# A change to a kernel

A Trainium2 kernel in raw Bass. Each change is traced through the code before it is run; then its result is given, and at the end why.

## The inputs

From the reference program:

~~~python
kernel_name = 'mk_lm_tower_d1_tok_ids512_r4_c87c1f'
~~~

The reference program's inputs, by name, type and shape:

~~~text
x: int32 [2, 2048]
L0_tok_W: float32 [128, 50257]
L0_tok_b: float32 [128]
L0_attn_w_qkv: float32 [128, 384]
L0_attn_w_out: float32 [128, 128]
L0_attn_b_out: float32 [128]
L0_attn_norm_g: float32 [1, 8, 1, 1]
L0_attn_norm_b: float32 [1, 8, 1, 1]
L0_ffn_ln_g: float32 [128]
L0_ffn_ln_b: float32 [128]
L0_ffn_Wq: float32 [128, 128]
L0_ffn_Wk: float32 [128, 128]
L0_ffn_Wv: float32 [128, 128]
L0_ffn_Wo: float32 [128, 128]
L0_ffn_qn_g: float32 [64]
L0_ffn_kn_g: float32 [64]
L0_ffn_gate_W: float32 [128, 8]
L0_ffn_gate_b: float32 [8]
L0_ffn_W1: float32 [8, 128, 512]
L0_ffn_b1: float32 [8, 512]
L0_ffn_W2: float32 [8, 512, 128]
L0_ffn_b2: float32 [8, 128]
~~~

## The kernel

This version passes the check below. Parts that the changes do not touch are left out, as marked.

~~~python
from contextlib import ExitStack
import numpy as np
import concourse.bass as bass
from concourse import mybir
F32 = mybir.dt.float32
F16 = mybir.dt.float16
I32 = mybir.dt.int32
ALU = mybir.AluOpType
ACT = mybir.ActivationFunctionType
AX = mybir.AxisListType.X
P = 128
B, N, D = 2, 2048, 128
NT = N // P
T = B * NT
HA, DA = 8, 16
HS, DS = 2, 64
E, FF = 8, 512
FT = FF // P
NQ = N // 512
CH = 512
LN_EPS = 1e-5
DOT_EPS = 1e-8 * D
L2_EPS = 1e-12
NEG = -60000.0
WS = 64.0
VW = 2 * DS + 1
XW = 2 * DA + 2
C_ID, C_U, C_L, C_LAST, C_ROW, C_HEAD, C_INV, C_POS = 0, 128, 256, 384, 512, 516, 524, 540
C_END = C_POS + NT * D
R_TB, R_BO, R_GB, R_NG, R_NB = 0, 128, 256, 264, 272
R_END = 280
K_LG, K_LB, K_QG, K_KG, K_B1 = 0, 1, 2, 3, 4
K_END = K_B1 + E * FT
def tower(nc, ids, emb_rows, consts, consts16, rows, cols, w_qkv, w_out, w_sm, w_o, w_gate, w12_rows, b2, out):
    with ExitStack() as ctx:
        def sb(name, shape, dt=F32):
            return ctx.enter_context(nc.sbuf_tensor(name, shape, dt))
        def sem(name):
            return ctx.enter_context(nc.semaphore(name))
        cst = sb("cst", [P, C_END])
        c16 = sb("c16", [P, K16 * P], F16)
        row = sb("row", [P, R_END])
        col = sb("col", [P, K_END])
        idx = sb("idx", [P, T], I32)
        wqkv = sb("wqkv", [P, 3, D])
        wout = sb("wout", [P, D])
        wsm = sb("wsm", [P, 3 * D])
        wo = sb("wo", [P, D])
        wgate = sb("wgate", [P, E])
        b2s = sb("b2s", [4 * E, 4 * D])
        mhalf = sb("mhalf", [P, 16])
        qkg8 = sb("qkg8", [P, 1])
        eps = sb("eps", [P, 10])
        ln_eps, l2_eps = eps[:, 0:2], eps[:, 2:10]
        credit = sb("credit", [P, 16])
        h_all = sb("h_all", [P, T, D])
        kh = sb("kh", [P, B * N], F16)
        kl = sb("kl", [P, B * N], F16)
        qh = sb("qh", [P, B * N], F16)
        ql = sb("ql", [P, B * N], F16)
        v16 = sb("v16", [P, T, HS, VW], F16)
        y2 = sb("y2", [P, B * N])
        yhi = y2[:, 0:B * N // 2].bitcast(F16)
        ylo = y2[:, B * N // 2:].bitcast(F16)
        arena = sb("arena", [P, 2 * E * FF])
        w12 = arena[:].bitcast(F16).rearrange("p (w z d) -> p w z d", z=2, d=D)
        ident = cst[:, C_ID:C_ID + P]
# ... lines 68 to 72 left out
        minus16, onehot = c16[:, 0:P], c16[:, P:2 * P]
# ... lines 74 to 78 left out
        def early(*dims):
            n = int(np.prod(dims))
            piece = room[:, taken[0]:taken[0] + n]
            taken[0] += n
            assert taken[0] <= 8448
            names_ = "abcd"[:len(dims)]
            return piece if len(dims) == 1 else piece.rearrange(
                f"p ({' '.join(names_)}) -> p {' '.join(names_)}", **dict(zip(names_[1:], dims[1:])))
# ... lines 87 to 122 left out
        def late(n, dt=F32):
            piece = room[:, later[0]:later[0] + n]
            later[0] += n
            assert later[0] <= 8448
            return piece.bitcast(F16) if dt == F16 else piece
        p32 = late(QR * CH).rearrange("p (i t) -> p i t", t=CH)
        phi = late(PR * CH // 2, F16).rearrange("p (i t) -> p i t", t=CH)
        plo = late(PR * CH // 2, F16).rearrange("p (i t) -> p i t", t=CH)
        oT, y32 = late(CH), late(CH)
        qm = late(CH, F16).rearrange("p (i t) -> p i t", t=CH)
        rl = sb("rl", [P, HS, 4])
        och = sb("och", [P, 4, D])
        gt = sb("gt", [P, 2, 4, E])
        gl = sb("gl", [P, 3, 4])
        gT = sb("gT", [4 * E, P])
        sqf = sq[:].rearrange("p b h j -> p (b h j)")
        stage = [sqf[:, 0:512], sqf[:, 512:1024]]
        scaled = [qkn[:].rearrange("p b e -> p (b e)"), qk2[:].rearrange("p b e -> p (b e)")]
        hid = cst[:, C_POS:C_POS + 4 * CH].rearrange("p (u t) -> p u t", u=4)
        hhi = sqf[:, 0:2 * CH].bitcast(F16).rearrange("p (u t) -> p u t", u=4)
        hlo = sqf[:, 2 * CH:4 * CH].bitcast(F16).rearrange("p (u t) -> p u t", u=4)
        gs = sb("gs", [P, B * NQ, 4, E])
        ps = ctx.enter_context(nc.psum_tensor("ps", [P, 8, 512], F32))
        names = """load_c load_a load_w load_s load_stage load_stage1 whigh_ready wlow_ready setup stats veps
            rstd hb_ready xn_ready xnT_ps xn0_sb xsT_sb x0_link qkT_ps qkT_sb qkv_ps qkv_sb dt_ps
            dt_sb sq_act sq_dve state_ps sgc_ready sg_ready x_ps var_ready r_ready gr_ready grmu_ready coef ao_ready aoT_ps
            aoT_sb pr_ps h1_ready attn0 attnT0_ps attnT0_sb front_link core_link direct_link pos_ready stats2
            st2_link agg2 rr_ready x2_ready x2T_ps hxT_sb qkv2_ps sqqk ss_ready rn_ready qkn_ready
            vhi_ready vlo_ready qkd_ps hi_ready lo_ready sm_ps sm_used max_link mneg mrow_ps mrow_sb s_ps
            s_used p_ready phi_dve plo_pool plo_dve pv_done o_link o_used oT_ps oT_sb y_ps yhi_ready ylo_ready
            lg_ps lg_link lg_ready eg_ready gate_ready gT_ps gT_sb b2_ps h2_ready hid_ps hid_ready hhi_ready
            hlo_even hlo_odd l2_link x_sb v_link ao_link w2_done eo_used stored"""
        S = {name: sem(name) for name in names.split()}
        GATHERED = [sem(f"gathered{c}") for c in range(NT)]
        NPIECE = 2 * E * FF // 512
        NEARLY = 13
        SUMS = [xall[i][:, :, D:].rearrange("p b (h w) -> p b h w", w=XW) for i in range(2)]
        V1 = [xall[i][:, :, 0:D] for i in range(2)]
        STAGED = ["load_stage", "load_stage1"]
        QB = [1, 6]
        RING = 4
        HBANK = [0, 1, 2, 3]
        EBANK = [4, 6]
        LAST = B * NQ - 1
        NEXP = B * NQ * E
        ds = bass.ds
        WAT = {c: [n for n in range(NEARLY) if n + 1 == c] for c in range(NT)}
        block = ctx.enter_context(nc.Block())
        @block.sync
        def _(sp):
            sp.dma_start(idx[:], ids).then_inc(S["load_c"], 16)
            sp.dma_start(row[:], rows).then_inc(S["load_a"], 16)
            sp.dma_start(cst[:, 0:C_POS + 2 * D], consts[:, 0:C_POS + 2 * D]).then_inc(S["load_a"], 16)
            sp.dma_start(wqkv[:].rearrange("p a d -> p (a d)"), w_qkv).then_inc(S["load_w"], 16)
            sp.dma_start(cst[:, C_POS + 2 * D:], consts[:, C_POS + 2 * D:]).then_inc(S["load_w"], 16)
            sp.dma_start(col[:], cols).then_inc(S["load_w"], 16)
            sp.dma_start(wout[:], w_out).then_inc(S["load_w"], 16)
            sp.dma_start(wsm[:], w_sm).then_inc(S["load_s"], 16)
            sp.dma_start(c16[:], consts16).then_inc(S["load_s"], 16)
            sp.dma_start(wo[:], w_o).then_inc(S["load_s"], 16)
            sp.dma_start(wgate[:], w_gate).then_inc(S["load_s"], 16)
            sp.dma_start(b2s[:], b2).then_inc(S["load_s"], 16)
            sp.wait_ge(S["var_ready"], 1)
            for n in range(2):
# ... lines 187 to 190 left out
            for m in range(B * NQ):
                c, b = m // B, m % B
                sp.wait_ge(S["eo_used"], (m + 1) * E * 4 + 8)
                for r in range(4):
                    t = b * N + c * CH + r * P
                    sp.dma_start(out[t:t + P, :], h_all[:, 8 * c + 2 * r + b, :]).then_inc(S["stored"], 16)
            sp.wait_ge(S["stored"], 16 * 4 * B * NQ)
        @block.gpsimd
        def _(pool):
            g = nc.gpsimd
            pool.wait_ge(S["load_c"], 16)
            def gather(t0, t1):
                for t in range(t0, t1):
                    g.indirect_dma_start(out=h_all[:, t, :], out_offset=None, in_=emb_rows,
                                         in_offset=bass.IndirectOffsetOnAxis(ap=idx[:, t:t + 1], axis=0)
                                         ).then_inc(GATHERED[t // B], 16)
# ... lines 207 to 210 left out
            gather(B, 2 * B)
            pool.wait_ge(S["setup"], 3)
            def front(c, par):
                pool.wait_ge(S["stats"], c + 1)
                g.tensor_tensor(rs[par][:], mv[par][:, :, 1], ln_eps, ALU.add).then_inc(S["veps"], 1)
                pool.wait_ge(S["veps"], c + 1)
                g.tensor_tensor(rs[par][:], rs[par][:], mhalf[:, 0:B], ALU.pow).then_inc(S["rstd"], 1)
            def out_bias(c):
                pool.wait_ge(S["xn_ready"], c + 1)
                g.tensor_tensor(h_all[:, ds(2 * c, 2), :], h_all[:, ds(2 * c, 2), :],
                                row[:, R_BO:R_BO + D].unsqueeze(1).to_broadcast([P, B, D]),
                                ALU.add).then_inc(S["hb_ready"], 1)
            def state_add(c):
                for b in range(B):
                    pool.wait_ge(S["sgc_ready"], 2 * c + b + 1)
                    g.tensor_tensor(sg[:, b], sg[:, b], sgc[:, b], ALU.add).then_inc(S["sg_ready"], 1)
            def coefs(c):
                pool.wait_ge(S["var_ready"], c + 1)
                g.tensor_tensor(sm[:, 4], sm[:, 3], mhalf[:].rearrange("p (b h) -> p b h", b=B),
                                ALU.pow).then_inc(S["r_ready"], 1)
                pool.wait_ge(S["r_ready"], c + 1)
                g.tensor_tensor(sm[:, 5], sm[:, 4], row[:, R_NG:R_NG + HA].unsqueeze(1).to_broadcast([P, B, HA]),
                                ALU.mult).then_inc(S["gr_ready"], 1)
                pool.wait_ge(S["gr_ready"], c + 1)
                g.tensor_tensor(sm[:, 6], sm[:, 5], sm[:, 0], ALU.mult).then_inc(S["grmu_ready"], 1)
                pool.wait_ge(S["grmu_ready"], c + 1)
                g.tensor_tensor(sm[:, 7], row[:, R_NB:R_NB + HA].unsqueeze(1).to_broadcast([P, B, HA]), sm[:, 6],
                                ALU.subtract).then_inc(S["coef"], 1)
            def last_coefs(b):
                n = NT + b
                pool.wait_ge(S["var_ready"], NT)
                g.tensor_tensor(sm[:, 4, b], sm[:, 3, b], mhalf[:, 0:HA], ALU.pow).then_inc(S["r_ready"], 1)
                pool.wait_ge(S["r_ready"], n)
                g.tensor_tensor(sm[:, 5, b], sm[:, 4, b], row[:, R_NG:R_NG + HA], ALU.mult).then_inc(S["gr_ready"], 1)
                pool.wait_ge(S["gr_ready"], n)
                g.tensor_tensor(sm[:, 6, b], sm[:, 5, b], sm[:, 0, b], ALU.mult).then_inc(S["grmu_ready"], 1)
                pool.wait_ge(S["grmu_ready"], n)
                g.tensor_tensor(sm[:, 7, b], row[:, R_NB:R_NB + HA], sm[:, 6, b], ALU.subtract).then_inc(S["coef"], 1)
            def weights_low(n):
                piece = w12[:, 4 * n:4 * n + 4]
                pool.wait_ge(S["whigh_ready"], n + 1)
                g.tensor_tensor(piece[:, :, 1, :], scaled[n % 2].rearrange("p (w d) -> p w d", d=D),
                                piece[:, :, 0, :], ALU.subtract).then_inc(S["wlow_ready"], 1)
            def both_norms(c):
                pool.wait_ge(S["stats2"], c + 1)
                g.tensor_tensor(rr[:, c, 1], rr[:, c, 0], mhalf[:, 0:B], ALU.pow).then_inc(S["rr_ready"], 1)
            front(0, 0)
# ... lines 258 to 264 left out
            g.memset(mpad[:], 0.0).then_inc(S["setup"], 1)
            pool.wait_ge(S["setup"], 10)
            pool.wait_ge(S["load_a"], 32)
            out_bias(0)
            out_bias(1)
# ... lines 270 to 291 left out
            def l2_factors(c):
                par = c % 2
                pool.wait_ge(S["ss_ready"], c + 1)
                g.tensor_tensor(ss[:, par, 1], ss[:, par, 0], l2_eps, ALU.add).then_inc(S["l2_link"], 1)
                pool.wait_ge(S["l2_link"], c + 1)
                g.tensor_tensor(ss[:, par, 2], ss[:, par, 1], mhalf[:, 0:8], ALU.pow).then_inc(S["rn_ready"], 1)
            both_norms(NT - 5)
# ... lines 299 to 304 left out
            coefs(NT - 2)
            l2_factors(0)
            both_norms(NT - 3)
            for c in range(NT):
                if c + 1 < NT:
                    l2_factors(c + 1)
                if c in (1, 2):
                    last_coefs(c - 1)
                if c == 3:
                    both_norms(NT - 2)
                if c == 8:
                    both_norms(NT - 1)
            def low_y(m):
                pool.wait_ge(S["yhi_ready"], m + 1)
                g.tensor_tensor(ylo[:, m * CH:(m + 1) * CH], y32, yhi[:, m * CH:(m + 1) * CH],
                                ALU.subtract).then_inc(S["ylo_ready"], 1)
            for s in range(NSTEP + LAG):
                for i in (2 * s, 2 * s + 1):
                    if s < NSTEP and on_pool(i):
                        lo = STEPS[s][2] * P
                        pool.wait_ge(S["p_ready"], copies(i))
                        if i >= PR:
                            pool.wait_ge(S["pv_done"], i - PR + 1)
                        g.tensor_tensor(plo[:, i % PR, lo:], p32[:, i % QR, lo:], phi[:, i % PR, lo:], ALU.subtract
                                        ).then_inc(S["plo_pool"], 1)
# ... lines 330 to 336 left out
        def _(act):
            a = nc.scalar
            def shifted(c, par, first=False):
                act.wait_ge(S["xnT_ps"], c + 1)
                a.copy(xnT[par].rearrange("p b t -> p (b t)"), ps[:, 0, 0:B * P]).then_inc(S["xn0_sb"], 1)
                if first:
                    act.wait_ge(S["x0_link"], 2)
                for b in range(B):
                    last = a.activation(xsT[par][:, b], ps[:, 0, b * P:(b + 1) * P], ACT.Identity, bias=x0[:, b:b + 1])
                last.then_inc(S["xsT_sb"], 1)
            def queries_keys(c, par, first=False):
                act.wait_ge(S["qkT_ps"], c + 1)
                if not first:
                    a.copy(kT[par].rearrange("p b t -> p (b t)"), ps[:, 1, B * P:])
                spread = ps[:, 1, B * P:] if first else ps[:, 1, 0:B * P]
                for z in range(4):
                    a.activation(qv[par][:, z].rearrange("p b t -> p (b t)"), spread,
                                 ACT.Copy, scale=cst[:, C_ROW + z:C_ROW + z + 1])
                a.copy(qT[par].rearrange("p b t -> p (b t)"), ps[:, 1, 0:B * P]).then_inc(S["qkT_sb"], 1)
            def rows_out(c, par, b, read=True):
                act.wait_ge(S["qkv_ps"], 2 * c + b + 1)
                if read and b == 0:
                    act.wait_ge(S["var_ready"], c - 1)
                a.copy(qk[par][:, b], ps[:, 2, 0:2 * D])
                a.copy(kv[par][:, b, :, 0:2 * DA].rearrange("p h (a e) -> p a h e", e=DA),
                       ps[:, 2, D:3 * D].rearrange("p (a h e) -> p a h e", a=2, e=DA)).then_inc(S["qkv_sb"], 1)
            def sums_out(c, cur, b, first=False, read=True):
                act.wait_ge(S["x_ps"], 2 * c + b + 1)
                if first:
                    a.copy(V1[cur][:, b], ps[:, 5 + b, 0:D])
                    a.copy(SUMS[cur][:, b, :, DA:2 * DA],
                           ps[:, 5 + b, D:D + HA * XW].rearrange("p (h w) -> p h w", w=XW)[:, :, DA:2 * DA]
                           ).then_inc(S["x_sb"], 1)
                else:
                    if read and b == 0:
                        act.wait_ge(S["ao_ready"], c - 1)
                    a.copy(xall[cur][:, b], ps[:, 5 + b, 0:D + HA * XW]).then_inc(S["x_sb"], 1)
            def ao_out(c):
                act.wait_ge(S["aoT_ps"], c + 1)
                a.copy(aoT.rearrange("p b t -> p (b t)"), ps[:, 0, B * P:]).then_inc(S["aoT_sb"], 1)
            def weights_high(n):
                act.wait_ge(S[STAGED[n % 2]], 16 * (n // 2 + 1))
                a.activation(w12[:, 4 * n:4 * n + 4, 0, :], stage[n % 2].rearrange("p (w d) -> p w d", d=D),
                             ACT.Copy, scale=WS)
                a.activation(scaled[n % 2], stage[n % 2], ACT.Copy, scale=WS).then_inc(S["whigh_ready"], 1)
            a.preload_act_table(ACT.Exp)
            shifted(0, 0, first=True)
# ... lines 384 to 421 left out
            def normed_T(c):
                act.wait_ge(S["x2T_ps"], c + 1)
                a.activation(hxT[c % 2].rearrange("p b t -> p (b t)"), ps[:, x2_bank(c), 0:B * P],
                             ACT.Identity, bias=col[:, K_LB:K_LB + 1], scale=col[:, K_LG:K_LG + 1]
                             ).then_inc(S["hxT_sb"], 1)
            def squares(c):
                q = QB[c % 2]
                act.wait_ge(S["qkv2_ps"], c + 1)
                if c:
                    act.wait_ge(S["ss_ready"], c)
                else:
                    act.wait_ge(S["wlow_ready"], NEARLY - 1)
                a.activation(qk2[:], ps[:, q:q + B, 0:2 * D], ACT.Square).then_inc(S["sqqk"], 1)
                a.copy(v16[:, 2 * c:2 * c + B, :, 0:DS],
                       ps[:, q:q + B, 2 * D:3 * D].rearrange("p b (h d) -> p b h d", h=HS)).then_inc(S["vhi_ready"], 1)
            def high_qk(c):
                act.wait_ge(S["qkd_ps"], c + 1)
                bank = t_bank(c)
                a.activation(chunk(qh, c), ps[:, bank, 0:2 * P].rearrange("p (b t) -> p b t", b=B),
                             ACT.Copy, scale=qkg8[:])
                a.activation(chunk(kh, c), ps[:, bank, 2 * P:].rearrange("p (b t) -> p b t", b=B),
                             ACT.Copy, scale=col[:, K_KG:K_KG + 1]).then_inc(S["hi_ready"], 1)
            normed_T(0)
            squares(0)
# ... lines 446 to 451 left out
            def step_b(c):
                if c + 2 < NT:
                    squares(c + 2)
                high_qk(c)
                if c == 4:
                    ao_out(NT - 1)
                if c + 3 < NT:
                    normed_T(c + 3)
            for c in range(BTAIL):
                step_b(c)
            def max_row(it):
                act.wait_ge(S["mrow_ps"], it + 1)
                a.copy(qm[:, it % 2], ps[:, 5, :]).then_inc(S["mrow_sb"], 1)
            def out_part(m, j):
                if j == 1:
                    act.wait_ge(S["oT_ps"], m + 1)
                    a.copy(oT, ps[:, 5, :]).then_inc(S["oT_sb"], 1)
                if j == 2:
                    act.wait_ge(S["y_ps"], m + 1)
                    if m:
                        act.wait_ge(S["ylo_ready"], m)
                    a.copy(y32, ps[:, 5, :])
                    a.copy(yhi[:, m * CH:(m + 1) * CH], ps[:, 5, :]).then_inc(S["yhi_ready"], 1)
                if j == 3:
                    act.wait_ge(S["lg_ready"], m + 1)
                    a.activation(gt[:, 1], gt[:, 0], ACT.Exp).then_inc(S["eg_ready"], 1)
                if j == 4:
                    act.wait_ge(S["gT_ps"], m + 1)
                    a.activation(gT[:], ps[0:4 * E, 5, 0:P], ACT.Copy, scale=WS).then_inc(S["gT_sb"], 1)
            max_row(0)
            for s in range(NSTEP + LAG + 6):
                if s < NSTEP:
                    lo = STEPS[s][2] * P
                    for i in (2 * s, 2 * s + 1):
                        act.wait_ge(S["s_ps"], s + 1)
                        if i >= QR:
                            act.wait_ge(S[low_sem(i - QR)], low_count(i - QR))
                        a.activation(p32[:, i % QR, lo:], ps[:, i % 3, lo:], ACT.Exp).then_inc(S["s_used"], 1)
                    if s in RAT:
                        max_row(RAT[s])
                    for i in (2 * s, 2 * s + 1):
# ... lines 493 to 506 left out
            for n in range(NEXP):
                for f in range(FT):
                    k = n % E * FT + f
                    act.wait_ge(S["hid_ps"], n * FT + f + 1)
                    act.wait_ge(S["hlo_even" if f % 2 == 0 else "hlo_odd"], 2 * n + f // 2 + 1)
                    a.activation(hid[:, f], ps[:, HBANK[f], :], ACT.Gelu_apprx_tanh,
                                 bias=col[:, K_B1 + k:K_B1 + k + 1], scale=1.0 / WS).then_inc(S["hid_ready"], 1)
                    if n * FT + f in ACT_AT:
                        out_part(LAST, ACT_AT.index(n * FT + f) + 1)
        @block.vector
        def _(dve):
# ... lines 518 to 521 left out
            def token_bias(c0, c1):
                v.tensor_tensor(pos[:, c0:c1], pos[:, c0:c1], row[:, R_TB:R_TB + D].unsqueeze(1).to_broadcast([P, c1 - c0, D]),
                                ALU.add).then_inc(S["pos_ready"], 1)
            dve.wait_ge(S["load_a"], 32)
            token_bias(0, 2)
            dve.wait_ge(S["pos_ready"], 1)
            def embed(c, par):
                h = h_all[:, ds(2 * c, 2), :]
                dve.wait_ge(GATHERED[c], 16 * B)
                v.tensor_tensor(h, h, cst[:, ds(C_POS + c * D, D)].unsqueeze(1).to_broadcast([P, B, D]),
                                ALU.add).then_inc(S["front_link"], 1)
                dve.wait_ge(S["front_link"], 2 * c + 1)
                v.memset(credit[:, 13:14], 0.0)
# ... lines 535 to 542 left out
            def normed(c, par):
                dve.wait_ge(S["rstd"], c + 1)
                dve.wait_ge(S["stats"], c + 1)
                for b in range(B):
                    last = v.tensor_scalar(xn[par][:, b], h_all[:, ds(2 * c + b, 1), :].rearrange("p a d -> p (a d)"),
                                           mv[par][:, b, 0:1], rs[par][:, b:b + 1], ALU.subtract, ALU.mult)
                last.then_inc(S["xn_ready"], 1)
            def state_out(c, b, first=False):
                dve.wait_ge(S["state_ps"], 2 * c + b + 1)
                if not first:
                    dve.wait_ge(S["sg_ready"], 2 * c + b - 1)
                v.tensor_tensor(sgc[:, b].rearrange("p (h w) -> p h w", w=XW),
                                ps[:, 7, 0:HA * XW].rearrange("p (h w) -> p h w", w=XW),
                                head.unsqueeze(2).to_broadcast([P, HA, XW]), ALU.mult).then_inc(S["sgc_ready"], 1)
            def h1_out(c):
                dve.wait_ge(S["pr_ps"], c + 1)
                dve.wait_ge(S["hb_ready"], c + 1)
                h = h_all[:, ds(2 * c, 2), :]
                v.tensor_tensor(h, ps[:, 0, B * P:].rearrange("p (b d) -> p b d", b=B), h, ALU.add
                                ).then_inc(S["h1_ready"], 1)
# ... lines 563 to 576 left out
            def link(ins):
                nonlocal links
                links += 1
                ins.then_inc(S["direct_link"], 1)
                dve.wait_ge(S["direct_link"], links)
# ... lines 582 to 636 left out
            def masked(c, b):
                dve.wait_ge(S["dt_ps"], 2 * c + b + 1)
                dve.wait_ge(S["x_ps"], 2 * c + b - 1)
                v.tensor_tensor(dtm[:, b], ps[:, 3:5, :].rearrange("p z (h j) -> p (z h) j", j=P),
                                upper.unsqueeze(1).to_broadcast([P, HA, P]), ALU.mult).then_inc(S["dt_sb"], 1)
            def stats2(c):
                par = c % 2
                dve.wait_ge(S["h1_ready"], c + 1)
                for b in range(B):
                    last = v.bn_stats(st2[:, par, b], h_all[:, 2 * c + b, :])
                last.then_inc(S["st2_link"], 1)
                dve.wait_ge(S["st2_link"], c + 1)
                for b in range(B):
                    last = v.bn_aggr(mv2[:, c, b], st2[:, par, b])
                last.then_inc(S["agg2"], 1)
                dve.wait_ge(S["agg2"], c + 1)
                v.tensor_scalar(rr[:, c, 0], mv2[:, c, :, 1], 1.0 + LN_EPS, LN_EPS * LN_EPS, ALU.mult, ALU.add
                                ).then_inc(S["stats2"], 1)
# ... lines 655 to 676 left out
            def normed2(c):
                par = c % 2
                dve.wait_ge(S["rr_ready"], c + 1)
                for b in range(B):
                    last = v.tensor_scalar(x2[par][:, b], h_all[:, 2 * c + b, :],
                                           mv2[:, c, b, 0:1], rr[:, c, 1, b:b + 1], ALU.subtract, ALU.mult)
                last.then_inc(S["x2_ready"], 1)
            def sum_squares(c):
                dve.wait_ge(S["sqqk"], c + 1)
                v.tensor_reduce(ss[:, c % 2, 0], qk2[:].rearrange("p b (g e) -> p (b g) e", e=DS), AX, ALU.add
                                ).then_inc(S["ss_ready"], 1)
            def low_v(c):
                q = QB[c % 2]
                dve.wait_ge(S["vhi_ready"], c + 1)
                v.tensor_tensor(v16[:, 2 * c:2 * c + B, :, DS + 1:],
                                ps[:, q:q + B, 2 * D:3 * D].rearrange("p b (h e) -> p b h e", h=HS),
                                v16[:, 2 * c:2 * c + B, :, 0:DS], ALU.subtract).then_inc(S["vlo_ready"], 1)
            def unit_qk(c):
                q = QB[c % 2]
                dve.wait_ge(S["rn_ready"], c + 1)
                if c:
                    dve.wait_ge(S["qkd_ps"], c)
                v.tensor_tensor(qkn[:].rearrange("p b (g e) -> p b g e", e=DS),
                                ps[:, q:q + B, 0:4 * DS].rearrange("p b (g e) -> p b g e", e=DS),
                                ss[:, c % 2, 2].rearrange("p (b g) -> p b g", b=B).unsqueeze(3)
                                .to_broadcast([P, B, 4, DS]), ALU.mult).then_inc(S["qkn_ready"], 1)
            def low_qk(c):
                bank = t_bank(c)
                dve.wait_ge(S["hi_ready"], c + 1)
                v.scalar_tensor_tensor(chunk(ql, c), ps[:, bank, 0:2 * P].rearrange("p (b t) -> p b t", b=B),
                                       qkg8[:], chunk(qh, c), ALU.mult, ALU.subtract)
                v.scalar_tensor_tensor(chunk(kl, c), ps[:, bank, 2 * P:].rearrange("p (b t) -> p b t", b=B),
                                       col[:, K_KG:K_KG + 1], chunk(kh, c), ALU.mult, ALU.subtract
                                       ).then_inc(S["lo_ready"], 1)
# ... lines 711 to 749 left out
            def single_max(i):
                r, h = i // HS, i % HS
                row_max(0, r, 0, (r + 1) * P, i, (h,))
            def step_b(c):
                unit_qk(c)
                if c + 1 < NT:
                    sum_squares(c + 1)
                if c == 0:
                    h1_out(NT - 2)
                if c + 3 < NT:
                    normed2(c + 3)
                if 0 <= c - 6 < 8:
                    single_max(c - 6)
                if c:
                    low_qk(c - 1)
                if c + 1 < NT:
                    low_v(c + 1)
                if c == 1:
                    variances(NT - 1, 1)
                if c == 2:
                    stats2(NT - 2)
                if c == 3:
                    outputs(NT - 1, 1)
                if c == 5:
                    h1_out(NT - 1)
                if c == 7:
                    stats2(NT - 1)
            for c in range(BTAIL):
                step_b(c)
            unit_qk(NT - 2)
            sum_squares(NT - 1)
            low_qk(NT - 3)
            low_v(NT - 1)
            def out_part(m, j):
                if j == 3:
                    lg = ps[:, 5, 0:4 * E].rearrange("p (r e) -> p r e", e=E)
                    dve.wait_ge(S["lg_ps"], m + 1)
                    v.tensor_tensor(gt[:, 0], lg, row[:, R_GB:R_GB + E].unsqueeze(1).to_broadcast([P, 4, E]), ALU.add
                                    ).then_inc(S["lg_link"], 1)
                    dve.wait_ge(S["lg_link"], 4 * m + 1)
                    v.tensor_reduce(gl[:, 0], gt[:, 0], AX, ALU.max).then_inc(S["lg_link"], 1)
                    dve.wait_ge(S["lg_link"], 4 * m + 2)
                    v.tensor_tensor(gt[:, 0], gt[:, 0], gl[:, 0].unsqueeze(2).to_broadcast([P, 4, E]), ALU.subtract
                                    ).then_inc(S["lg_ready"], 1)
                if j == 4:
                    dve.wait_ge(S["eg_ready"], m + 1)
                    v.tensor_reduce(gl[:, 1], gt[:, 1], AX, ALU.add).then_inc(S["lg_link"], 1)
                    dve.wait_ge(S["lg_link"], 4 * m + 3)
                    v.reciprocal(gl[:, 2], gl[:, 1]).then_inc(S["lg_link"], 1)
                    dve.wait_ge(S["lg_link"], 4 * m + 4)
                    v.scalar_tensor_tensor(gs[:, m], gt[:, 1], 1.0 / WS, gl[:, 2].unsqueeze(2).to_broadcast([P, 4, E]),
                                           ALU.mult, ALU.mult).then_inc(S["gate_ready"], 1)
                if j == 5:
                    dve.wait_ge(S["b2_ps"], m + 1)
                    hc = h_all[:, ds(8 * (m // 2) + m % 2, 4, step=2), :]
                    v.tensor_tensor(hc, ps[:, 5, :].rearrange("p (r d) -> p r d", r=4), hc, ALU.add
                                    ).then_inc(S["h2_ready"], 1)
            def head_out(it):
                dve.wait_ge(S["pv_done"], 2 * (FIRST + [NSTEP])[it + 1])
                if it:
                    dve.wait_ge(S["oT_ps"], it)
                o = ps[:, 6:8, 0:4 * (DS + 1)].rearrange("p h (r e) -> p h r e", r=4)
                v.reciprocal(rl[:], o[:, :, :, DS]).then_inc(S["o_link"], 1)
                dve.wait_ge(S["o_link"], it + 1)
                v.tensor_tensor(och[:].rearrange("p r (h d) -> p h r d", h=HS), o[:, :, :, 0:DS],
                                rl[:].unsqueeze(3).to_broadcast([P, HS, 4, DS]), ALU.mult).then_inc(S["o_used"], 1)
            for s in range(NSTEP + LAG + 8):
                if s == 0:
# ... lines 818 to 850 left out
            def add_rows(n, r):
                m = n // E
                hr = h_all[:, (m // 2) * 8 + m % 2 + 2 * r, :]
                if r == 0 and n % E == 0:
                    dve.wait_ge(S["h2_ready"], m + 1)
                    dve.wait_ge(S["gate_ready"], m + 1)
                if r == 0:
                    dve.wait_ge(S["w2_done"], n * FT + FT + RING)
                    dve.wait_ge(S["eo_used"], n * 4 + 8)
                v.scalar_tensor_tensor(hr, ps[:, EBANK[n % 2], r * D:(r + 1) * D], gs[:, m, r, n % E:n % E + 1], hr,
                                       ALU.mult, ALU.add).then_inc(S["eo_used"], 1)
            def halves(n, f):
                s = n * FT + f
                dve.wait_ge(S["hid_ready"], s + 1 + RING)
                dve.wait_ge(S["w2_done"], s + 1)
                v.tensor_copy(hhi[:, f], hid[:, f]).then_inc(S["hhi_ready"], 1)
                if n and f >= 2:
                    add_rows(n - 1, 2 * f - 4)
                    add_rows(n - 1, 2 * f - 3)
                dve.wait_ge(S["hhi_ready"], s + 1)
                v.tensor_tensor(hlo[:, f], hid[:, f], hhi[:, f], ALU.subtract
                                ).then_inc(S["hlo_even" if f % 2 == 0 else "hlo_odd"], 1)
            for n in range(NEXP):
                for f in range(FT):
# ... lines 875 to 880 left out
        def _(pe):
            t_ = nc.tensor
            def mm(o, l, r, start=True, stop=True):
                return t_.matmul(o, l, r, start=start, stop=stop, skip_group_check=True)
            def xn_T(c, par, first=False):
                pe.wait_ge(S["xn_ready"], c + 1)
                if not first:
                    pe.wait_ge(S["xsT_sb"], c)
                    pe.wait_ge(S["h1_ready"], c - 2)
                for b in range(B):
                    last = t_.transpose(ps[:, 0, b * P:(b + 1) * P], xn[par][:, b], ident)
                last.then_inc(S["xnT_ps"], 1)
            def project(c, par, first=False):
                pe.wait_ge(S["xsT_sb"], c + 1)
                if not first:
                    pe.wait_ge(S["qkT_sb"], c)
                mm(ps[:, 1, 0:B * P], wqkv[:, 0], xnT[par].rearrange("p b t -> p (b t)"))
                mm(ps[:, 1, B * P:], wqkv[:, 1], xsT[par].rearrange("p b t -> p (b t)")).then_inc(S["qkT_ps"], 1)
            def project_rows(c, par, b, first=False):
                if not (first and b == 0):
                    pe.wait_ge(S["qkv_sb"], 2 * c + b)
                mm(ps[:, 2, 0:D], xnT[par][:, b], wqkv[:, 0])
                mm(ps[:, 2, 2 * D:3 * D], xnT[par][:, b], wqkv[:, 2])
                mm(ps[:, 2, D:2 * D], xsT[par][:, b], wqkv[:, 1]).then_inc(S["qkv_ps"], 1)
            def out_T(c):
                pe.wait_ge(S["ao_ready"], c + 1)
                for b in range(B):
                    last = t_.transpose(ps[:, 0, (B + b) * P:(B + b + 1) * P], ao[:, b], ident)
                last.then_inc(S["aoT_ps"], 1)
            def out_project(c):
                pe.wait_ge(S["aoT_sb"], c + 1)
                for b in range(B):
                    last = mm(ps[:, 0, (B + b) * P:(B + b + 1) * P], aoT[:, b], wout[:])
                last.then_inc(S["pr_ps"], 1)
            def dots(par, b, still, moving, bank=3):
                for z in range(2):
                    half = slice(z * 64, (z + 1) * 64)
                    last = mm(ps[:, bank + z, :].rearrange("p (v t) -> p v t", v=4), still[par][half, b], moving[par][half, :, b])
                last.then_inc(S["dt_ps"], 1)
# ... lines 920 to 1027 left out
            def unit_T(c):
                pe.wait_ge(S["qkn_ready"], c + 1)
                if c >= 2:
                    pe.wait_ge(S["lo_ready"], c - 1)
                if c == NT - 1:
                    pe.wait_ge(S["vlo_ready"], NT)
                for i in range(4):
                    b = i % 2
                    last = t_.transpose(ps[:, t_bank(c), i * P:(i + 1) * P],
                                        qkn[:, b, i // 2 * P:(i // 2 + 1) * P], ident)
                last.then_inc(S["qkd_ps"], 1)
# ... lines 1039 to 1060 left out
            def step_b(c):
                if c + 2 < NT:
                    pe.wait_ge(S["qkn_ready"], c + 1)
                    project2(c + 2)
                if c == 4:
                    pe.wait_ge(S["hxT_sb"], 7)
                    out_T(NT - 1)
                if c == 5:
                    pe.wait_ge(S["hxT_sb"], 8)
                    out_project(NT - 1)
                unit_T(c)
                if c + 3 < NT:
                    normed_T(c + 3)
                if c < 5:
                    for i in range(NWARM):
                        mm(ps[:, 5, :], minus16, c16[:, 0:CH])
                if 0 <= c - 5 < 8:
                    row_scores((c - 5) // HS, (c - 5) % HS)
            def mask(o, z, h, negative):
                half = slice(h * DS, (h + 1) * DS)
                return mm(o, spread16[z][half], negative[z][half], start=False)
            def row_scores(r, h):
                if (r, h) == (0, 0):
                    pe.wait_ge(S["hi_ready"], 4)
                else:
                    pe.wait_ge(S["sm_used"], 2 * r + h)
                half, w = slice(h * DS, (h + 1) * DS), (r + 1) * P
                mm(ps[:, 5, 0:w], qh[half, r * P:w], kh[half, 0:w], stop=False)
                for z in range(2):
                    last = mask(ps[:, 5, w - P:w], z, h, neg_qk)
                last.then_inc(S["sm_ps"], 1)
# ... lines 1092 to 1127 left out
            def max_row(it):
                nonlocal bank5
                pe.wait_ge(S["mneg"], it + 1)
                if it:
                    pe.wait_ge(*bank5)
                for r in range(4):
                    last = mm(ps[:, 5, r * P:(r + 1) * P], mpad[:, r].rearrange("p h e -> p (h e)"), minus16)
                last.then_inc(S["mrow_ps"], 1)
                if it:
                    bank5 = S["mrow_sb"], it + 1
# ... lines 1138 to 1167 left out
            def out_part(m, j):
# ... lines 1169 to 1171 left out
                    pe.wait_ge(S["o_used"], m + 1)
                    for r in range(4):
                        last = t_.transpose(ps[:, 5, r * P:(r + 1) * P], och[:, r], ident)
                    last.then_inc(S["oT_ps"], 1)
                    bank5 = S["oT_sb"], m + 1
                if j == 2:
                    pe.wait_ge(*bank5)
                    pe.wait_ge(S["oT_sb"], m + 1)
                    mm(ps[:, 5, :], wo[:], oT).then_inc(S["y_ps"], 1)
                    bank5 = S["yhi_ready"], m + 1
                if j == 3:
                    pe.wait_ge(*bank5)
                    pe.wait_ge(S["yhi_ready"], m + 1)
                    for r in range(4):
                        last = mm(ps[:, 5, r * E:(r + 1) * E], y32[:, r * P:(r + 1) * P], wgate[:])
                    last.then_inc(S["lg_ps"], 1)
                    bank5 = S["lg_ready"], m + 1
                if j == 4:
                    pe.wait_ge(*bank5)
                    pe.wait_ge(S["gate_ready"], m + 1)
                    t_.transpose(ps[0:4 * E, 5, 0:P], gs[:, m].rearrange("p r e -> p (r e)"), ident).then_inc(S["gT_ps"], 1)
                    bank5 = S["gT_sb"], m + 1
                if j == 5:
                    pe.wait_ge(*bank5)
                    pe.wait_ge(S["gT_sb"], m + 1)
                    for r in range(4):
                        last = mm(ps[:, 5, r * D:(r + 1) * D], gT[:], b2s[:, r * D:(r + 1) * D])
                    last.then_inc(S["b2_ps"], 1)
                    bank5 = S["h2_ready"], m + 1
            def values(s, h):
                it, kt, r0, diag = STEPS[s]
                b = ITEMS[it][1]
                first = s in FIRST
                if s == 0 and h == 0:
                    pe.wait_ge(S["lo_ready"], NT)
                if first and it and h == 0:
                    pe.wait_ge(S["o_used"], it)
                i = 2 * s + h
                pe.wait_ge(S[low_sem(i)], low_count(i))
                vt = v16[:, 2 * kt + b, h, :]
                for r in range(r0, 4):
                    o = ps[:, 6 + h, r * (DS + 1):(r + 1) * (DS + 1)]
                    mm(o, phi[:, i % PR, r * P:(r + 1) * P], vt[:, 0:DS + 1], start=first and r == 0)
                    mm(o[:, 0:DS], phi[:, i % PR, r * P:(r + 1) * P], vt[:, DS + 1:], start=False)
                    last = mm(o, plo[:, i % PR, r * P:(r + 1) * P], vt[:, 0:DS + 1], start=False)
                last.then_inc(S["pv_done"], 1)
# ... lines 1218 to 1249 left out
            def up(n, f):
                pe.wait_ge(S["hid_ready"], n * FT + f + 1)
                if n % E == 0 and f == 0:
                    pe.wait_ge(S["ylo_ready"], n // E + 1)
                w = n % E * FT + f
                y = slice(n // E * CH, (n // E + 1) * CH)
                o = ps[:, HBANK[f], :]
                mm(o, w12[:, w, 0, :], yhi[:, y], stop=False)
                mm(o, w12[:, w, 0, :], ylo[:, y], start=False, stop=False)
                mm(o, w12[:, w, 1, :], yhi[:, y], start=False).then_inc(S["hid_ps"], 1)
            def down(n, f):
                pe.wait_ge(S["hlo_even" if f % 2 == 0 else "hlo_odd"], 2 * n + f // 2 + 1 + 2)
                if f == 0:
                    pe.wait_ge(S["eo_used"], 4 * n + 4)
                w = E * FT + n % E * FT + f
                for r in range(4):
                    o = ps[:, EBANK[n % 2], r * D:(r + 1) * D]
                    hi, lo = hhi[:, f, r * P:(r + 1) * P], hlo[:, f, r * P:(r + 1) * P]
                    mm(o, hi, w12[:, w, 0, :], start=(f == 0 and r == 0), stop=False)
                    mm(o, hi, w12[:, w, 1, :], start=False, stop=False)
                    last = mm(o, lo, w12[:, w, 0, :], start=False, stop=f == FT - 1)
                last.then_inc(S["w2_done"], 1)
            for f in range(FT - 1):
                up(0, f)
# ... lines 1274 to 1282 left out
ALONE = (1, 2)
def plan():
    items = [(c, b) for c in range(NQ) for b in range(B)]
    steps, first, parts = [], [], []
    k = 8
    for it, (c, b) in enumerate(items):
        first.append(len(steps))
        steps += [(it, 4 * c + d, d, True) for d in range(4)] + [(it, kt, 0, False) for kt in range(4 * c)]
        if it:
            for kb in range(c + 1):
                for r in range(4):
                    parts.append((it, r, kb, CH if kb < c else (r + 1) * P, k))
                    k += HS if it in ALONE else 1
    due = [None, 2, 6] + [f - 3 for f in first[3:]]
    mslot, done, credit = {}, 0, 0.0
    for s in range(1, len(steps)):
        left = [(sum(p[0] <= it for p in parts) - done, due[it] - s) for it in range(1, len(items)) if due[it] >= s]
        credit += max((n / (d + 1) for n, d in left), default=0)
        count = max([int(credit + 1e-6)] + [n - 2 * d for n, d in left])
        for part in parts[done:done + count]:
            mslot.setdefault(s, []).append(part)
        done, credit = done + count, max(credit - count, 0)
    assert done == len(parts)
    for it in range(1, len(items)):
        assert max(s for s, ps in mslot.items() for p in ps if p[0] == it) <= due[it]
    rat = {first[it] - 1: it for it in range(1, len(items))}
    o_at = [e - 1 + LAG for e in first[1:] + [len(steps)]]
    y_at = []
    for m in range(len(items)):
        y_at.append(max(o_at[m], y_at[-1] + 9) if m else o_at[0])
    return items, steps, first, mslot, rat, o_at, y_at
BTAIL = NT - 2
NWARM = 4
PR, QR = 6, 6
WLATE = [52, 60, 66]
LAG = 2
K16 = 8
PE_Y, ACT_Y, DVE_Y = [1, 2, 3, 7, 8], [1, 2, 4, 7], [3, 5, 9]
ITEMS, STEPS, FIRST, MSLOT, RAT, OAT, YAT = plan()
NSTEP = len(STEPS)
NMAX = 8 + sum(HS if part[0] in ALONE else 1 for parts in MSLOT.values() for part in parts)
PE_AT, ACT_AT, DVE_AT = [1, 6, 11, 18, 23], [5, 10, 16, 22], [12, 16, 24]
def chunk(x, c):
    return x[:].rearrange("p (b t) -> p b t", b=B)[:, :, c * P:(c + 1) * P]
def t_bank(c):
    return 6 if c == NT - 1 else 3 + c % 2
def x2_bank(c):
    return {0: 1, 1: 7, 2: 5}.get(c, 0)
def on_pool(i):
    s = i // 2
    if s >= NSTEP - 18:
        return i % 2 == 0
    return i % 2 == 0 or len(MSLOT.get(s, ())) != 1 or s < 16 or s % 2 == 0
def rounded(i):
    return i >= 2 * (NSTEP - 18) and i % 2 == 1
def copies(i):
    return sum(not rounded(j) for j in range(i + 1))
def low_sem(i):
    return "plo_pool" if on_pool(i) else "plo_dve"
def low_count(i):
    return sum(on_pool(j) == on_pool(i) for j in range(i + 1))
# ... lines 1344 to 1370 left out
def kernel(**inputs):
    import concourse.bacc as _bacc
    from concourse import mybir as _mybir
    from concourse.bass_utils import run_bass_kernel_spmd as _run
    a = {k: np.asarray(v) for k, v in inputs.items()}
    c, c16 = constants()
    rows = np.concatenate([a["L0_tok_b"], a["L0_attn_b_out"], a["L0_ffn_gate_b"],
                           a["L0_attn_norm_g"].reshape(-1), a["L0_attn_norm_b"].reshape(-1)])
    cols = np.concatenate([a["L0_ffn_ln_g"][:, None], a["L0_ffn_ln_b"][:, None],
                           np.tile(a["L0_ffn_qn_g"], 2)[:, None], np.tile(a["L0_ffn_kn_g"], 2)[:, None],
                           a["L0_ffn_b1"].reshape(E * FT, P).T], axis=1)
    b2 = np.zeros((4, E, 4, D), np.float32)
    for r in range(4):
        b2[r, :, r] = a["L0_ffn_b2"]
    b2 = b2.reshape(4 * E, 4 * D)
    arrays = {
        "ids": a["x"].reshape(B, NT, P).transpose(2, 1, 0).reshape(P, T),
        "emb_rows": a["L0_tok_W"].T,
        "consts": c, "consts16": c16,
        "rows": np.broadcast_to(rows[None, :], (P, R_END)),
        "cols": cols,
        "w_qkv": a["L0_attn_w_qkv"], "w_out": a["L0_attn_w_out"],
        "w_sm": np.concatenate([a["L0_ffn_Wq"], a["L0_ffn_Wk"], a["L0_ffn_Wv"]], axis=1),
        "w_o": a["L0_ffn_Wo"], "w_gate": a["L0_ffn_gate_W"],
        "w12_rows": np.concatenate([a["L0_ffn_W1"].transpose(1, 0, 2).reshape(D, E * FF),
                                    a["L0_ffn_W2"].reshape(E * FT, P, D).transpose(1, 0, 2).reshape(P, E * FT * D)],
                                   axis=1),
# ... lines 1398 to 1401 left out
    args = [nc.dram_tensor(k, v.shape, _mybir.dt.from_np(v.dtype), kind="ExternalInput").ap()
            for k, v in arrays.items()]
    args.append(nc.dram_tensor("out", (B * N, D), F32, kind="ExternalOutput").ap())
# ... lines 1405 to 1408 left out
~~~

## The check

Each version is built for the chip and then run in the instruction-level simulator with its race detector on. The run must end, and the outputs must be finite and agree with the reference within bounds. A version can fail by a data race, a semaphore race, a deadlock, NaN or inf, wrong values, a read of memory that it has not written, or a refusal by the build. The simulator fills memory that was never written with NaN and refuses most reads of bytes that still belong to an earlier tile.

## Change 1, to the kernel above

~~~diff
--- before.py
+++ after.py
@@ -47,7 +47,9 @@
         wsm = sb("wsm", [P, 3 * D])
         wo = sb("wo", [P, D])
         wgate = sb("wgate", [P, E])
-        b2s = sb("b2s", [4 * E, 4 * D])
+        b2s = sb("b2s", [12 * E, 4 * D])
+        b2h = sb("b2h", [12 * E, 4 * D], F16)
+        wg16 = sb("wg16", [P, 2, E], F16)
         mhalf = sb("mhalf", [P, 16])
         qkg8 = sb("qkg8", [P, 1])
         eps = sb("eps", [P, 10])
@@ -134,7 +136,8 @@
         och = sb("och", [P, 4, D])
         gt = sb("gt", [P, 2, 4, E])
         gl = sb("gl", [P, 3, 4])
-        gT = sb("gT", [4 * E, P])
+        g16 = sb("g16", [P, 3, 4, E], F16)
+        gT = sb("gT", [12 * E, P], F16)
         sqf = sq[:].rearrange("p b h j -> p (b h j)")
         stage = [sqf[:, 0:512], sqf[:, 512:1024]]
         scaled = [qkn[:].rearrange("p b e -> p (b e)"), qk2[:].rearrange("p b e -> p (b e)")]
@@ -151,7 +154,7 @@
             vhi_ready vlo_ready qkd_ps hi_ready lo_ready sm_ps sm_used max_link mneg mrow_ps mrow_sb s_ps
             s_used p_ready phi_dve plo_pool plo_dve pv_done o_link o_used oT_ps oT_sb y_ps yhi_ready ylo_ready
             lg_ps lg_link lg_ready eg_ready gate_ready gT_ps gT_sb b2_ps h2_ready hid_ps hid_ready hhi_ready
-            hlo_even hlo_odd l2_link x_sb v_link ao_link w2_done eo_used stored"""
+            hlo_even hlo_odd wg_hi wg_ready b2_hi b2_ready gh_link l2_link x_sb v_link ao_link w2_done eo_used stored"""
         S = {name: sem(name) for name in names.split()}
         GATHERED = [sem(f"gathered{c}") for c in range(NT)]
         NPIECE = 2 * E * FF // 512
@@ -314,6 +317,12 @@
                     both_norms(NT - 2)
                 if c == 8:
                     both_norms(NT - 1)
+            pool.wait_ge(S["load_s"], 80)
+            g.tensor_copy(b2h[:], b2s[:]).then_inc(S["b2_hi"], 1)
+            pool.wait_ge(S["b2_hi"], 1)
+            middle = slice(4 * E, 8 * E)
+            g.tensor_tensor(b2h[middle], b2s[middle], b2h[middle], ALU.subtract).then_inc(S["b2_ready"], 1)
+            pool.wait_ge(S["b2_ready"], 1)
             def low_y(m):
                 pool.wait_ge(S["yhi_ready"], m + 1)
                 g.tensor_tensor(ylo[:, m * CH:(m + 1) * CH], y32, yhi[:, m * CH:(m + 1) * CH],
@@ -477,7 +486,7 @@
                     a.activation(gt[:, 1], gt[:, 0], ACT.Exp).then_inc(S["eg_ready"], 1)
                 if j == 4:
                     act.wait_ge(S["gT_ps"], m + 1)
-                    a.activation(gT[:], ps[0:4 * E, 5, 0:P], ACT.Copy, scale=WS).then_inc(S["gT_sb"], 1)
+                    a.activation(gT[:], ps[0:12 * E, 5, 0:P], ACT.Copy, scale=-1.0).then_inc(S["gT_sb"], 1)
             max_row(0)
             for s in range(NSTEP + LAG + 6):
                 if s < NSTEP:
@@ -774,6 +783,13 @@
                     h1_out(NT - 1)
                 if c == 7:
                     stats2(NT - 1)
+                if c == 8:
+                    dve.wait_ge(S["load_s"], 80)
+                    v.tensor_scalar(wg16[:, 0], wgate[:], WS, None, ALU.mult).then_inc(S["wg_hi"], 1)
+                if c == 9:
+                    dve.wait_ge(S["wg_hi"], 1)
+                    v.scalar_tensor_tensor(wg16[:, 1], wgate[:], WS, wg16[:, 0], ALU.mult, ALU.subtract
+                                           ).then_inc(S["wg_ready"], 1)
             for c in range(BTAIL):
                 step_b(c)
             unit_qk(NT - 2)
@@ -784,8 +800,8 @@
                 if j == 3:
                     lg = ps[:, 5, 0:4 * E].rearrange("p (r e) -> p r e", e=E)
                     dve.wait_ge(S["lg_ps"], m + 1)
-                    v.tensor_tensor(gt[:, 0], lg, row[:, R_GB:R_GB + E].unsqueeze(1).to_broadcast([P, 4, E]), ALU.add
-                                    ).then_inc(S["lg_link"], 1)
+                    v.scalar_tensor_tensor(gt[:, 0], lg, 1.0 / WS, row[:, R_GB:R_GB + E].unsqueeze(1)
+                                           .to_broadcast([P, 4, E]), ALU.mult, ALU.add).then_inc(S["lg_link"], 1)
                     dve.wait_ge(S["lg_link"], 4 * m + 1)
                     v.tensor_reduce(gl[:, 0], gt[:, 0], AX, ALU.max).then_inc(S["lg_link"], 1)
                     dve.wait_ge(S["lg_link"], 4 * m + 2)
@@ -798,7 +814,13 @@
                     v.reciprocal(gl[:, 2], gl[:, 1]).then_inc(S["lg_link"], 1)
                     dve.wait_ge(S["lg_link"], 4 * m + 4)
                     v.scalar_tensor_tensor(gs[:, m], gt[:, 1], 1.0 / WS, gl[:, 2].unsqueeze(2).to_broadcast([P, 4, E]),
-                                           ALU.mult, ALU.mult).then_inc(S["gate_ready"], 1)
+                                           ALU.mult, ALU.mult).then_inc(S["gh_link"], 1)
+                    dve.wait_ge(S["gh_link"], 2 * m + 1)
+                    v.tensor_scalar(g16[:, 0:2], gs[:, m].unsqueeze(1).to_broadcast([P, 2, 4, E]), WS, None, ALU.mult
+                                    ).then_inc(S["gh_link"], 1)
+                    dve.wait_ge(S["gh_link"], 2 * m + 2)
+                    v.scalar_tensor_tensor(g16[:, 2], gs[:, m], WS, g16[:, 0], ALU.mult, ALU.subtract
+                                           ).then_inc(S["gate_ready"], 1)
                 if j == 5:
                     dve.wait_ge(S["b2_ps"], m + 1)
                     hc = h_all[:, ds(8 * (m // 2) + m % 2, 4, step=2), :]
@@ -1181,22 +1203,25 @@
                     bank5 = S["yhi_ready"], m + 1
                 if j == 3:
                     pe.wait_ge(*bank5)
-                    pe.wait_ge(S["yhi_ready"], m + 1)
+                    pe.wait_ge(S["wg_ready"], 1)
+                    pe.wait_ge(S["ylo_ready"], m + 1)
                     for r in range(4):
-                        last = mm(ps[:, 5, r * E:(r + 1) * E], y32[:, r * P:(r + 1) * P], wgate[:])
+                        o, at = ps[:, 5, r * E:(r + 1) * E], m * CH + r * P
+                        mm(o, yhi[:, at:at + P], wg16[:, 0], stop=False)
+                        mm(o, yhi[:, at:at + P], wg16[:, 1], start=False, stop=False)
+                        last = mm(o, ylo[:, at:at + P], wg16[:, 0], start=False)
                     last.then_inc(S["lg_ps"], 1)
                     bank5 = S["lg_ready"], m + 1
                 if j == 4:
                     pe.wait_ge(*bank5)
                     pe.wait_ge(S["gate_ready"], m + 1)
-                    t_.transpose(ps[0:4 * E, 5, 0:P], gs[:, m].rearrange("p r e -> p (r e)"), ident).then_inc(S["gT_ps"], 1)
+                    mm(ps[0:12 * E, 5, 0:P], g16[:].rearrange("p z r e -> p (z r e)"), minus16).then_inc(S["gT_ps"], 1)
                     bank5 = S["gT_sb"], m + 1
                 if j == 5:
                     pe.wait_ge(*bank5)
                     pe.wait_ge(S["gT_sb"], m + 1)
-                    for r in range(4):
-                        last = mm(ps[:, 5, r * D:(r + 1) * D], gT[:], b2s[:, r * D:(r + 1) * D])
-                    last.then_inc(S["b2_ps"], 1)
+                    pe.wait_ge(S["b2_ready"], 1)
+                    mm(ps[:, 5, :], gT[:], b2h[:]).then_inc(S["b2_ps"], 1)
                     bank5 = S["h2_ready"], m + 1
             def values(s, h):
                 it, kt, r0, diag = STEPS[s]
@@ -1317,7 +1342,7 @@
 WLATE = [52, 60, 66]
 LAG = 2
 K16 = 8
-PE_Y, ACT_Y, DVE_Y = [1, 2, 3, 7, 8], [1, 2, 4, 7], [3, 5, 9]
+PE_Y, ACT_Y, DVE_Y = [1, 2, 4, 7, 8], [1, 2, 5, 7], [4, 6, 9]
 ITEMS, STEPS, FIRST, MSLOT, RAT, OAT, YAT = plan()
 NSTEP = len(STEPS)
 NMAX = 8 + sum(HS if part[0] in ALONE else 1 for parts in MSLOT.values() for part in parts)
@@ -1382,7 +1407,7 @@
     b2 = np.zeros((4, E, 4, D), np.float32)
     for r in range(4):
         b2[r, :, r] = a["L0_ffn_b2"]
-    b2 = b2.reshape(4 * E, 4 * D)
+    b2 = np.tile(b2.reshape(4 * E, 4 * D), (3, 1))
     arrays = {
         "ids": a["x"].reshape(B, NT, P).transpose(2, 1, 0).reshape(P, T),
         "emb_rows": a["L0_tok_W"].T,
~~~

### Trace

1. The diff in order.
   - Buffers: `b2s` grows to 96 partitions. New are `b2h` [96, 512] fp16, `wg16` [P, 2, 8] fp16 and `g16` [P, 3, 4, 8] fp16. `gT` becomes [96, 128] fp16.
   - Semaphores: `wg_hi`, `wg_ready`, `b2_hi`, `b2_ready`, `gh_link`.
   - Pool: builds `b2h` after the norms loop.
   - ACT j=4: copies 96 rows of bank 5 with scale -1.
   - DVE: builds `wg16` at c = 8 and 9; j=3 rescales the logits; j=4 builds `g16`.
   - PE: j=3 uses split fp16 operands, j=4 multiplies by `minus16`, j=5 is one matmul.
   - Slots: `PE_Y`, `ACT_Y`, `DVE_Y` move. Host: `b2` is tiled three times.

2. Space and names. Per partition, `b2h` adds 1024 bytes, `wg16` 32 and `g16` 192, while `gT` falls from 512 to 256. Growth is about 1 KiB; left-out allocations prevent a total. Five semaphores join a list of well under 200, against the 256 on the core, of which some are reserved.

3. Is `b2h` filled correctly? `load_s` is incremented by `wsm`, `c16`, `wo`, `wgate` and `b2s`: five times 16 is 80, and Pool waits for 80. The host array is (32, 512) tiled to (96, 512), matching `b2s`. Pool copies all 96 rows, increments `b2_hi`, waits for 1, then replaces rows 32:64 by `b2s - b2h`. The result is high, low, high. All operands are SBUF, the slice starts at partition 32, and the in-place subtract uses identical addresses. PE waits for `b2_ready` 1 before reading, which closes this.

4. Is `wg16` ready? `BTAIL` is 14, so DVE reaches c = 8 and c = 9. Row 0 is fp16(64·w), with `wg_hi` after it; row 1 waits for `wg_hi` 1 and holds 64·w minus row 0. PE j=3 waits for `wg_ready` 1. No one writes these bytes again.

5. Logit arithmetic. For each r the group is yhi·hi with start, yhi·lo, ylo·hi, giving 64·y·w up to a tiny dropped product. The next r's start clears the bank's written bits, not data, as the Trainium skill's PSUM page states, and r's group is already finished. DVE then computes lg/64 plus bias, with one PSUM input and one SBUF input. Shapes are [P, 4, 8] throughout. Values stay right.

6. Are y operands ordered? `yhi` columns m·512 onward are complete at `yhi_ready` m+1; Pool's `low_y` waits for that and increments `ylo_ready`. PE j=3 now waits for `ylo_ready` m+1, which covers both; `bank5` holds `yhi_ready` m+1 or a later bank user. The removed direct PE read of `y32` only lessens a hazard: ACT's next write to it still waits for `ylo_ready` m, after its remaining reader.

7. Gate arithmetic. `gs` is gate/64 and increments `gh_link` to 2m+1. DVE waits, writes `g16[:, 0:2]` = fp16(gate), raising it to 2m+2; waits, writes `g16[:, 2]` = gate minus high. For m=0 the waits are 1 and 2, for m=3 7 and 8, for m=7 15 and 16. Only DVE increments it, each after the previous wait. `gate_ready` now comes after `gs` is known finished, so `add_rows` still sees complete `gs`. The broadcast input is [P, 2, 4, 8], three free dims, with the same output shape.

8. Transpose by matmul. `g16` flattened is [128, 96], `minus16` [128, 128], both fp16, so the output is [96, 128] in bank 5. Does `minus16` mean minus identity? `constants` is left out; `max_row` uses it to turn `mpad` columns into rows, which fits minus identity in fp16. Then ACT's scale -1 restores the sign. One nonzero product per output keeps fp16 values exact. The former scale WS is replaced by the WS inside `g16`, so gates arrive unscaled.

9. Bias matmul. Stationary `gT` [96, 128], moving `b2h` [96, 512], output [128, 512], one bank. Rows are (z, r, e) in both: high·high, high·low, low·high. The host block `b2[r, :, r]` is diagonal in r, so columns r·128 onward collect only slab r. This equals the old four matmuls.

10. Reuse of single buffers. `g16` for m+1: DVE's j=5 of m waits for `b2_ps` m+1, which PE raises after `gT_sb`, itself after PE's read of `g16`; later DVE writes follow. `gT` for m+1: ACT waits for `gT_ps` m+2, raised by a later PE matmul, and MATMULs complete in program order per the Trainium skill. Both close.

11. Slot moves and `bank5`. The plan gives FIRST 0, 4, 8, 16, 24, 36, 48, 64, NSTEP 80, and YAT 5, 14, 23, 32, 41, 50, 65, 81. For m=0 PE parts fall at 6, 7, 9, 12, 13; for m=3 at 33, 34, 36, 39, 40; for m=6 at 66, 67, 69, 72, 73. `max_row` falls at 3, 7, 15, 23, 35, 47, 63. At 35, j=3 formerly shared the step with `max_row(5)`; now the row comes a step before it. PE waits for `yhi_ready` 4, writes, sets `bank5` to `mrow_sb` 6, and j=3 at 36 waits for that. ACT copies that row at its own step 35. DVE j=3 at 36 follows PE's 36, ACT j=3 is 37, DVE j=4 38, PE j=4 39, ACT j=4 39, DVE j=5 41. The producer never sits in a later step than its consumer.

12. Could the new `ylo_ready` wait hang PE? The line placing `low_y(m)` in Pool's step loop is left out. ACT produces `yhi` at YAT+2, PE needs `ylo` at YAT+4, two steps later; Pool's subtracts in between need `p_ready` of steps whose scores PE issues earlier, and `pv_done` of steps three back. No printed line forms a cycle. For the last m, PE part 3 is at index 11 and ACT's y part at 10; Pool has only `low_y` to do there, since step subtracts end at NSTEP. `up` at n = 56 already needed the same count 8, so the increment exists.

13. Forecast. The riskiest new access is PE's read of `ylo` at j=3, closed by `pe.wait_ge(S["ylo_ready"], m + 1)`; what remains open is Pool's unseen `low_y` slot and the unseen contents of `minus16`. Operands, scales and counts agree on the printed lines, so a pass is expected.

Verdict before the run: it passes the check (chance of passing: 84 in 100).

### Result

The version passed the check. It also gave the right result on a Trainium2 chip.

## Why change 1 passed

A near version failed with a data race:

~~~text
RaceCondition: Serialization hazard (Pool instruction with Q7 core 0 reading SBUF partitions 32-47 then Pool instruction with Q7 core 2 reading SBUF partitions 32-47): the earlier instruction is Pool instruction #256 and engine Pool is only synchronized with Pool instructions through #255 when the current instruction issues; two Q7 cores both reading, or both writing, the same 16 SBUF partitions at the same time can corrupt data and hang the Pool engine (seen on trn2 hardware). Make the Pool engine wait for the earlier instruction's completion before it issues the current one.
Earlier instruction:
[cut]
~~~

From that version to this one:

~~~diff
--- before.py
+++ after.py
@@ -323,4 +323,5 @@
             middle = slice(4 * E, 8 * E)
             g.tensor_tensor(b2h[middle], b2s[middle], b2h[middle], ALU.subtract).then_inc(S["b2_ready"], 1)
+            pool.wait_ge(S["b2_ready"], 1)
             def low_y(m):
                 pool.wait_ge(S["yhi_ready"], m + 1)
~~~

The easiest place to break is on Pool, just after the bias split. `g.tensor_tensor(b2h[middle], b2s[middle], b2h[middle], ALU.subtract)` starts at partition 32, because `middle` is 32 to 64. Q7 cores are counted from the operand's start partition (a settled fact), so core 0 serves partitions 32-47 and core 1 serves 48-63. The next Pool compute instructions start at partition 0, where core 2 serves 32-47.

The Trainium skill's GPSIMD page says consecutive Pool instructions are not a barrier between Q7 cores. The message adds the deciding rule: two cores both reading, or both writing, the same 16 partitions can corrupt data and hang Pool.

The line that keeps this right is the trailing `pool.wait_ge(S["b2_ready"], 1)`. It makes Pool wait for the subtract's completion. The near version lacks only this line, and its message names core 0, then core 2, on partitions 32-47. Pool was synchronized through #255, not #256. Instruction #256 fits the subtract: it is the one printed Pool compute instruction that starts at partition 32, and the added wait on its semaphore removes the fault. The later one is cut from the message, likely the first `plo` subtract in the step loop.

Before the subtract, the same shift is guarded by `pool.wait_ge(S["b2_hi"], 1)` after the start-0 copy. PE's own wait for `b2_ready` does not order Pool's next compute instruction behind the subtract.

The trace in hindsight. The outcome was reached without the real risk. Step 3 ordered the copy before the subtract and PE's read, but never looked at the Pool instruction after the subtract or at the trailing wait.

Step 13 is false: "The riskiest new access is PE's read of `ylo`". The near version's run shows the riskiest was Pool's subtract starting at partition 32, closed by the trailing `b2_ready` wait.

The slot numbers of step 11 recount correctly. Step 8 rested on the left-out `constants`, and step 12 on the unseen `low_y` slot. The run's correct values settle the sign of `minus16`; its ending settles the hang doubt for this build.

To carry over. When a change adds a Pool compute instruction on a partition slice that does not start at 0, check for completion waits on Pool both before it and before the next Pool instruction that touches the same partitions through other cores.
